# A change to a kernel

A Trainium2 kernel in raw Bass. Each change is traced through the code before it is run; then its result is given, and at the end why.

## The inputs

From the reference program:

~~~python
kernel_name = 'mk_adj_resnorm_d1_adj_r2_7bb461'
_drawn_inputs = setup_inputs
def setup_inputs(seed: int=0):
    np.random.seed(seed)
    _w = jnp.asarray
    def _rec_inputs():
        import jax
        import jax.numpy as jnp
        _gk = jax.random.key(seed)
        x = 7.22e-05 + 1 * jax.random.normal(jax.random.fold_in(_gk, 1), (16, 512, 512), jnp.float32)
        _w = (1.0 + jnp.arange(512, dtype=jnp.float32)) ** (-0.5)
        _w = _w / _w.mean()
        _pij = jnp.clip(0.0078125 * _w[:, None] * _w[None, :], 0.0, 1.0)
        _a = jax.random.uniform(jax.random.fold_in(_gk, 2), (512, 512)) < _pij
        _a = jnp.logical_or(_a, jnp.eye(512, dtype=bool))
        _af = _a.astype(jnp.float32)
        adj = _af
        return (x, adj)
    x, adj = _rec_inputs()
    def _L0_gnn_setup():
        import jax, jax.numpy as jnp
        import numpy as np
        EPS = 1e-08
        def _row_stochastic_causal(A, causal_mask):
            A = A * causal_mask
            deg = jnp.maximum(A.sum(axis=-1, keepdims=True), EPS)
            return A / deg
        key = jax.random.key(seed)
        k = jax.random.split(key, 5)
        B, N, D = (4, 1024, 512)
        s = 1.0 / np.sqrt(D)
        h = jax.random.normal(k[0], (B, N, D), dtype=jnp.float32)
        W_lang = jax.random.normal(k[1], (D, D), dtype=jnp.float32) * s
        W_grav = jax.random.normal(k[2], (D, D), dtype=jnp.float32) * s
        W_V = jax.random.normal(k[3], (D, D), dtype=jnp.float32) * s
        W_O = jax.random.normal(k[4], (D, D), dtype=jnp.float32) * s
        causal_mask = jnp.tril(jnp.ones((N, N), dtype=jnp.float32))
        gate_logit = jnp.zeros((), jnp.float32)
        log_sigma = jnp.zeros((), jnp.float32)
        return {'h': h, 'causal_mask': causal_mask, 'W_lang': W_lang, 'W_grav': W_grav, 'W_V': W_V, 'W_O': W_O, 'gate_logit': gate_logit, 'log_sigma': log_sigma}
    _L0_gnn_all = _L0_gnn_setup()
    _L0_gnn_in = {k: v for k, v in _L0_gnn_all.items() if k in ('W_lang', 'W_grav', 'W_V', 'W_O', 'gate_logit', 'log_sigma')}
    del _L0_gnn_all
    return {'x': x, 'adj': adj, 'L0_gnn_W_lang': _L0_gnn_in['W_lang'], 'L0_gnn_W_grav': _L0_gnn_in['W_grav'], 'L0_gnn_W_V': _L0_gnn_in['W_V'], 'L0_gnn_W_O': _L0_gnn_in['W_O'], 'L0_gnn_gate_logit': _L0_gnn_in['gate_logit'], 'L0_gnn_log_sigma': _L0_gnn_in['log_sigma']}
def setup_inputs(seed=0):
    import zlib
    import numpy as np
    out = dict(_drawn_inputs(seed))
    spreads = {}
    factors = {}
    for name, (base, spread) in spreads.items():
        noise = np.random.default_rng([zlib.crc32(name.encode()), seed]).standard_normal(out[name].shape)
        drawn = base * np.exp(spread * noise) if base else spread * noise
        out[name] = jnp.asarray(drawn.astype(out[name].dtype))
    for name, factor in factors.items():
        out[name] = (out[name] * factor).astype(out[name].dtype)
    return out
~~~

## The kernel

This version passes the check below. Parts that the changes do not touch are left out, as marked.

~~~python
from contextlib import ExitStack
import concourse.bass as bass
from concourse import mybir
ALU = mybir.AluOpType
ACT = mybir.ActivationFunctionType
F32 = mybir.dt.float32
F32R = mybir.dt.float32r
P = 128
EPS_DEG = 1e-8
EPS_NORM = 1e-8
EPS_LN = 1e-5
RING = 4
Q = 32
WARM_UP = 10
G_BLOCKS = [(0, 1, 2), (1, 2, 3), (2, 3), (0, 3)]
OFF_BLOCKS = [(i, j) for i in range(4) for j in G_BLOCKS[i] if j != i]
START = [(kind, k) for k in range(4) for kind in ("xT", "wgT")] + [("wlT", k) for k in range(4)]
PROLOGUE = ([("zg", k) for k in range(4)] + [("zl", k) for k in range(3)] + [("wvo", k) for k in range(4)]
            + [("zl", 3)] + [("u", k) for k in range(4)])
BATCH = ([("zg", 1, 0), ("hsq", 0, 0), ("zg", 1, 1), ("zg", 1, 2), ("zg", 1, 3), ("r", 0, 0), ("zl", 1, 0),
          ("zl", 1, 1), ("zl", 1, 2), ("zl", 1, 3), ("u", 1, 0), ("u", 1, 1), ("u", 1, 2), ("u", 1, 3)]
         + [("out", 0, i) for i in range(4)])
LAST = (BATCH[:5] + [BATCH[6], BATCH[5]] + BATCH[7:10]
# ... lines 24 to 27 left out
SPLIT = ("zg", "zl", "u", "kT")
def splits(tiles):
    return [t for t in tiles if t[0] in SPLIT]
class Stream:
    def __init__(self, names, tiles, split, first):
        self.place = {t: n for n, t in enumerate(names)}
        self.place_split = {t: n for n, t in enumerate(splits(names))}
        self.tiles, self.split, self.first = tiles, split, first
    def number(self, name):
        return self.tiles + self.place[name]
    def upto(self, name):
        return self.tiles + (self.place[name] + 1)
    def split_upto(self, name):
        return self.split + (self.place_split[name] + 1)
    def bank(self, name):
        return (self.first + self.place[name]) % RING
def graph_attention(nc, x, adj, w_lang, w_grav, w_v, w_o, gate_logit, log_sigma, out):
    B, N, D = x.shape
    T = N // P
    QN = P // Q
# ... lines 48 to 51 left out
    out_rows = out.rearrange("b (t p) d -> b t p d", p=P)
    x_blocks = x.rearrange("b (c j) (k a i) -> b a j k c i", j=Q, k=T, i=Q)
    w_o_blocks = w_o.rearrange("(c j) (k a i) -> a j k c i", j=Q, k=T, i=Q)
    def natural(w):
        return w.rearrange("(t p) d -> p t d", p=P)
    with ExitStack() as ctx:
        def sb(name, shape, dt=F32):
            return ctx.enter_context(nc.sbuf_tensor(name, shape, dt))
        def sem(name):
            return ctx.enter_context(nc.semaphore(name))
        def hi_lo(name):
            return sb(name + "_hi", [P, T, D], F32R), sb(name + "_lo", [P, T, D], F32R)
        wgT, wlT, wvo = hi_lo("wgT"), hi_lo("wlT"), hi_lo("wvo")
        xT, zg, zl, kT = hi_lo("xT"), hi_lo("zg"), hi_lo("zl"), hi_lo("kT")
# ... lines 66 to 70 left out
        al = sb("al", [P, T, N])
        mask = sb("mask", [P, T, N])
        mask_r = sb("mask_r", [P, T, N])
        off = sb("off", [P, len(OFF_BLOCKS), P])
        row = sb("row", [P, N])
        ident = sb("ident", [P, P])
        diag_out = sb("diag_out", [P, T, P], mybir.dt.bfloat16)
        hsq = sb("hsq", [P, T])
        nsq = sb("nsq", [P, T])
        wait_carrier = sb("wait_carrier", [P, 2, 2])
        hsq_wide = sb("hsq_wide", [P, P // T, T])
        r_wide = sb("r_wide", [P, P // T, T])
        nsq_max = sb("nsq_max", [P, T])
        r = sb("r", [P, T])
        sum_g = sb("sum_g", [P, T])
        sum_l = sb("sum_l", [P, T])
        deg = sb("deg", [P, 5, T])
        scale_g = sb("scale_g", [P, T])
        scale_l = sb("scale_l", [P, T])
        bn = sb("bn", [P, T, 6])
        mv = sb("mv", [P, T, 2])
        var_eps = sb("var_eps", [P, T])
        rstd = sb("rstd", [P, T])
        neg_half = sb("neg_half", [P, T])
        scal = sb("scal", [P, 12])
        gate_in, sig_in = scal[:, 0:1], scal[:, 1:2]
        gate_exp, sigma, gate_1p = scal[:, 2:3], scal[:, 3:4], scal[:, 4:5]
        w_l, w_g, sigma2, inv_sigma2 = scal[:, 5:6], scal[:, 6:7], scal[:, 7:8], scal[:, 8:9]
        wg_nat, wl_nat, wo_blocks, wv_nat, wv, woT = al, ag, mask_r, xb, u[1], kT
        y_last = xb
        g_bank = [ctx.enter_context(nc.psum_tensor(f"g_bank{i}", [P, N], F32)) for i in range(T)]
        ring = [ctx.enter_context(nc.psum_tensor(f"ring{i}", [P, N], F32)) for i in range(RING)]
        xb_loaded, y_loaded, stored = sem("xb_loaded"), sem("y_loaded"), sem("stored")
        y_last_loaded = sem("y_last_loaded")
        x0_loaded = [sem(f"x0_loaded{k}") for k in range(T)]
        wg_loaded = [sem(f"wg_loaded{k}") for k in range(T)]
        wl_loaded, wo_loaded, wv_loaded = sem("wl_loaded"), sem("wo_loaded"), sem("wv_loaded")
        adj_loaded, scalars_loaded = sem("adj_loaded"), sem("scalars_loaded")
        start_ready, start_hi, start_evacuated = sem("start_ready"), sem("start_hi"), sem("start_evacuated")
        ident_cleared, ident_ready, mask_ready = sem("ident_cleared"), sem("ident_ready"), sem("mask_ready")
        neg_half_ready, scalar_exps, scalar_step = sem("neg_half_ready"), sem("scalar_exps"), sem("scalar_step")
        wv_hi, wv_split = sem("wv_hi"), sem("wv_split")
        table_loaded = sem("table_loaded")
        whole_transposed, whole_hi, whole_split = sem("whole_transposed"), sem("whole_hi"), sem("whole_split")
        stream_ready, hi_written, evacuated = sem("stream_ready"), sem("hi_written"), sem("evacuated")
        gg_rows, gg_diag, gg_off, gg_full = sem("gg_rows"), sem("gg_diag"), sem("gg_off"), sem("gg_full")
        gg_copied, gl_copied = sem("gg_copied"), sem("gl_copied")
        gl_rows, gl_diag, gl_off, gl_full = sem("gl_rows"), sem("gl_diag"), sem("gl_off"), sem("gl_full")
        r_clamped, r_ready, mask_r_ready = sem("r_clamped"), sem("r_ready"), sem("mask_r_ready")
        first_mask_r_ready = sem("first_mask_r_ready")
        hsq_widened, r_widened = sem("hsq_widened"), sem("r_widened")
        exp_arg, exp_done, ag_masked, ag_scaled = sem("exp_arg"), sem("exp_done"), sem("ag_masked"), sem("ag_scaled")
        al_masked, k_ready = sem("al_masked"), sem("k_ready")
        deg_step = sem("deg_step")
        DEG_G, DEG_ALL = 3, 7
        bn_written, moments, var_ready, rstd_ready, y_done = (
            sem("bn_written"), sem("moments"), sem("var_ready"), sem("rstd_ready"), sem("y_done"))
        k_blocks = sem("k_blocks")
        kT_hi_written = sem("kT_hi_written")
        kT_split = sem("kT_split")
        off_stored = sem("off_stored")
        off_loaded = sem("off_loaded")
        k_turned = nc.dram_tensor("k_turned", [T, P, N], F32).ap()
# ... lines 134 to 136 left out
        off_turned = nc.dram_tensor("off_turned", [2, P, len(OFF_BLOCKS) * P], F32).ap()
        off_by_part = off_turned.rearrange("g (b j) (d r) -> g d j b r", j=Q, d=QN)
        off_wide = off[:, :, :].rearrange("p s n -> p (s n)")
        def fetch_off(engine, which, b, parts):
            g = ("g", "l").index(which)
            engine.wait_ge(off_stored, b * 32 + (g + 1) * 16)
            for d in parts:
                engine.dma_start(off_wide[d * Q:(d + 1) * Q, :].rearrange("j (b r) -> j b r", b=QN),
                                 off_by_part[g, d]).then_inc(off_loaded, 16)
        def fetch_k(engine, b, i, parts):
            engine.wait_ge(k_stored[i], b * 16 + 16)
            for d in parts:
                engine.dma_start(al[d * Q:(d + 1) * Q, i, :].rearrange("j (b r) -> j b r", b=QN),
                                 k_by_part[i, d]).then_inc(k_loaded[i], 16)
        SP_PARTS, ACT_PARTS = (0, 1), (2, 3)
        block = ctx.enter_context(nc.Block())
        def all_batches(engine, batch, last_two):
            per, per_split = len(BATCH), len(splits(BATCH))
            for b in range(B - 2):
                batch(b, b % 2, Stream(BATCH, b * per + n_pro, b * per_split + n_pro, b * per % RING))
            b = B - 2
            last_two(b, Stream(LAST, b * per + n_pro, b * per_split + n_pro, 0))
        @block.sync
        def _(sp):
            def load_blocks(tile, blocks, loaded):
                for a in range(QN):
                    sp.dma_start(tile[a * Q:(a + 1) * Q, :, :].rearrange("j k (c i) -> j k c i", i=Q),
                                 blocks[a]).then_inc(loaded, 16)
            def store_rows(b, rows=y):
                for i in range(T):
                    sp.wait_ge(y_done, b * T + (i + 1))
                    sp.dma_start(out_rows[b][i], rows[:, i, :]).then_inc(stored, 16)
            def load_residual(b):
                sp.wait_ge(stored, b * (16 * T))
                sp.dma_start(y[:, :, :], x_rows[b]).then_inc(y_loaded, 16)
            for k in range(T):
                sp.dma_start(y[:, :, k * P:(k + 1) * P], x_rows[0][:, :, k * P:(k + 1) * P])\
                    .then_inc(x0_loaded[k], 16)
            sp.dma_start(wl_nat[:, :, :], natural(w_lang)).then_inc(wl_loaded, 16)
            sp.dma_start(wv_nat[:, :, :], natural(w_v)).then_inc(wv_loaded, 16)
            load_blocks(wo_blocks, w_o_blocks, wo_loaded)
            sp.dma_start(gate_in, gate_logit.to_broadcast([P, 1])).then_inc(scalars_loaded, 16)
            sp.dma_start(sig_in, log_sigma.to_broadcast([P, 1])).then_inc(scalars_loaded, 16)
            sp.dma_start(mask[:, :, :], natural(adj)).then_inc(adj_loaded, 16)
            sp.wait_ge(wv_split, T)
            load_blocks(xb, x_blocks[1], xb_loaded)
            def turn_off(which, b, rows_done):
                g = ("g", "l").index(which)
                sp.wait_ge(rows_done, b * T + T)
                sp.dma_start(off_turned[g], off_wide).then_inc(off_stored, 16)
                fetch_off(sp, which, b, SP_PARTS)
            def turn_k(b):
                for i in range(T):
                    sp.wait_ge(k_blocks, b * T + (i + 1))
                    sp.dma_start(k_turned[i], ag[:, i, :]).then_inc(k_stored[i], 16)
                    if i:
                        fetch_k(sp, b, i - 1, SP_PARTS)
                fetch_k(sp, b, T - 1, SP_PARTS)
            def load_x(b):
                sp.wait_ge(whole_transposed, b * T)
                load_blocks(xb, x_blocks[b], xb_loaded)
            def batch(b, parity, stream):
                turn_off("g", b, gg_off)
                load_x(b + 2)
                turn_off("l", b, gl_off)
                if b:
                    load_residual(b)
                turn_k(b)
                store_rows(b)
            def last_two(b, stream):
                load_residual(b)
                sp.wait_ge(whole_transposed, b * T + 2 * T)
                sp.dma_start(y_last[:, :, :], x_rows[b + 1]).then_inc(y_last_loaded, 16)
                store_rows(b)
                store_rows(b + 1, y_last)
            all_batches(sp, batch, last_two)
            sp.wait_ge(stored, 16 * T * B)
        @block.tensor
        def _(pe):
            def claim_bank(n):
                if not isinstance(n, int) or n >= RING:
                    pe.wait_ge(evacuated, n - (RING - 1))
            def transposed(bank, blocks):
                for j, blk in enumerate(blocks):
                    last = nc.tensor.transpose(bank[:, j * P:(j + 1) * P], blk, ident[:, :])
                return last
            def product_step(psum, left, right, k):
                (lh, ll), (rh, rl) = left(k), right(k)
                nc.tensor.matmul(psum, lh, rh, start=k == 0, stop=False)
                nc.tensor.matmul(psum, lh, rl, start=False, stop=False)
                return nc.tensor.matmul(psum, ll, rh, start=False, stop=k == T - 1)
            def product(psum, left, right):
                for k in range(T):
                    last = product_step(psum, left, right, k)
                return last
            def column_block(pair, i):
                return lambda k: tuple(t[:, k, i * P:(i + 1) * P] for t in pair)
            def whole_row(pair):
                return lambda k: tuple(t[:, k, :] for t in pair)
            def project(bank, kind, i):
                if kind == "zg":
                    last = product(bank[:, :], column_block(wgT, i), whole_row(xT))
                elif kind == "zl":
                    last = product(bank[:, :], column_block(wlT, i), whole_row(xT))
                else:
                    last = product(bank[:, :], column_block(xT, i), whole_row(wvo))
                last.then_inc(stream_ready, 1)
            def gram_row(z, i, rows_done):
                step = G_BLOCKS[i][1] - G_BLOCKS[i][0]
                cols = slice(G_BLOCKS[i][0], G_BLOCKS[i][-1] + 1, step)
                psum = g_bank[i][:, :].rearrange("p (c n) -> p c n", n=P)[:, cols, :]
                right = [t[:, :, :].rearrange("p k (c n) -> p k c n", n=P) for t in z]
                product(psum, column_block(z, i), lambda k: tuple(t[:, k, cols, :] for t in right))\
                    .then_inc(rows_done, 1)
            def mirror(full):
                for s, (i, j) in enumerate(OFF_BLOCKS):
                    last = nc.tensor.transpose(g_bank[j][:, i * P:(i + 1) * P], off[:, s, :], ident[:, :])
                last.then_inc(full, 1)
            pe.wait_ge(ident_ready, 1)
            for _ in range(WARM_UP):
                nc.tensor.transpose(g_bank[0][:, 0:P], ident[:, :], ident[:, :])
            def start_tile(kind, k):
                n = START.index((kind, k))
                if n >= T:
                    pe.wait_ge(start_evacuated, n - (T - 1))
                if kind == "xT":
                    pe.wait_ge(x0_loaded[k], 16)
                elif kind == "wgT":
                    pe.wait_ge(wg_loaded[k], 16)
                elif k == 0:
                    pe.wait_ge(wl_loaded, 16)
                src = {"xT": y, "wgT": wg_nat, "wlT": wl_nat}[kind]
                transposed(g_bank[n % T], [src[:, j, k * P:(k + 1) * P] for j in range(T)]).then_inc(start_ready, 1)
            def start_zg_step(k):
                pe.wait_ge(start_evacuated, START.index(("wgT", k)) + 1)
                for i in range(T):
                    last = product_step(ring[i][:, :], column_block(wgT, i), whole_row(xT), k)
                    if k == T - 1:
                        last.then_inc(stream_ready, 1)
            for kind, k in START[:4]:
                start_tile(kind, k)
            start_zg_step(0)
            for k in range(1, T - 1):
                start_tile("xT", k + 1)
                start_tile("wgT", k + 1)
                start_zg_step(k)
            for k in range(T):
                start_tile("wlT", k)
            start_zg_step(T - 1)
            for n, (kind, i) in enumerate(PROLOGUE):
# ... lines 287 to 290 left out
                if (kind, i) == ("zl", 0):
                    pe.wait_ge(start_evacuated, len(START))
                elif (kind, i) == ("wvo", 0):
                    pe.wait_ge(wv_split, T)
                    pe.wait_ge(whole_split, T)
                elif (kind, i) == ("u", 0):
                    pe.wait_ge(evacuated, PROLOGUE.index(("wvo", T - 1)) + 1)
                if kind == "wvo":
                    product(bank[:, :], column_block(wv, i), whole_row(woT)).then_inc(stream_ready, 1)
                else:
                    project(bank, kind, i)
            class Steps:
                def __init__(self, b, stream):
                    self.b, self.stream = b, stream
                def begin(self, name):
                    claim_bank(self.stream.number(name))
                    return ring[self.stream.bank(name)]
                def gram_g(self, db, row_tiles=range(T)):
                    for i in row_tiles:
                        gram_row(zg, i, gg_rows)
                def gram_l(self, db):
                    for i in range(T):
                        pe.wait_ge(exp_arg, (self.b + db) * T + (i + 1))
                        gram_row(zl, i, gl_rows)
                def mirror_g(self, db):
                    pe.wait_ge(gg_off, (self.b + db) * T + T)
                    mirror(gg_full)
                    self.hsq_as_rows(db)
                def hsq_as_rows(self, db):
                    pe.wait_ge(hsq_widened, (self.b + db) + 1)
                    self.column_as_rows("hsq", db, hsq_wide)
                def mirror_l(self, db):
                    pe.wait_ge(gl_off, (self.b + db) * T + T)
                    mirror(gl_full)
                def r_as_rows(self, db):
                    pe.wait_ge(r_widened, (self.b + db) + 1)
                    self.column_as_rows("r", db, r_wide)
                def column_as_rows(self, kind, db, wide):
                    bank = self.begin((kind, db, 0))
                    nc.tensor.transpose(bank[:, 0:P], wide[:, :, :].rearrange("p s t -> p (s t)"), ident[:, :])\
                        .then_inc(stream_ready, 1)
                def project(self, kind, i):
                    bank = self.begin((kind, 1, i))
                    if (kind, i) == ("zg", 0):
                        pe.wait_ge(whole_split, self.b * T + 2 * T)
                    project(bank, kind, i)
                def transpose_k(self, db, i):
                    bank = self.begin(("kT", db, i))
                    pe.wait_ge(k_ready, (self.b + db) * T + (i + 1))
                    transposed(bank, [al[:, i, j * P:(j + 1) * P] for j in range(T)]).then_inc(stream_ready, 1)
                def aggregate(self, db, i, parity, by_dma=False):
                    bank = self.begin(("out", db, i))
                    if by_dma:
                        pe.wait_ge(kT_split, self.b * T + (i + 1))
                    else:
                        pe.wait_ge(evacuated, self.stream.upto(("kT", db, i)))
                    kT_i = [t[:, i, :].rearrange("p (k n) -> p k n", n=P) for t in kT]
                    product(bank[:, :], lambda k: tuple(t[:, k, :] for t in kT_i), whole_row(u[parity]))\
                        .then_inc(stream_ready, 1)
            def batch(b, parity, stream):
                s = Steps(b, stream)
                s.gram_g(0)
                s.project("zg", 0)
                s.hsq_as_rows(0)
                s.project("zg", 1)
                s.project("zg", 2)
                s.gram_l(0)
                s.project("zg", 3)
                s.r_as_rows(0)
                for i in range(T):
                    s.project("zl", i)
                for i in range(T):
                    s.project("u", i)
                for i in range(T):
                    s.aggregate(0, i, parity, by_dma=True)
            def last_two(b, stream):
# ... lines 367 to 378 left out
                s.project("u", 0)
                pe.wait_ge(evacuated, stream.upto(("zg", 1, T - 1)))
                pe.wait_ge(al_masked, b * T + T)
                s.gram_g(1, range(T - 1))
                s.transpose_k(0, 0)
# ... lines 384 to 395 left out
                s.project("u", 2)
                s.project("u", 3)
                s.transpose_k(1, 0)
                s.aggregate(0, 3, 0)
                s.transpose_k(1, 1)
                pe.wait_ge(evacuated, stream.upto(("u", 1, T - 1)))
                for i in range(T):
                    s.aggregate(1, i, 1)
                    if i + 2 < T:
                        s.transpose_k(1, i + 2)
            all_batches(pe, batch, last_two)
        @block.scalar
        def _(act):
            act.wait_ge(neg_half_ready, 1)
            nc.scalar.activation(gate_1p, neg_half[:, 0:1], ACT.Exp).then_inc(table_loaded, 1)
            for k in range(T):
                act.dma_start(wg_nat[:, :, k * P:(k + 1) * P], natural(w_grav)[:, :, k * P:(k + 1) * P])\
                    .then_inc(wg_loaded[k], 16)
            def split_hi(bank, ready, pair, i):
                act.wait_ge(stream_ready, ready)
                nc.scalar.activation(pair[0][:, i, :], bank[:, :], ACT.Copy).then_inc(hi_written, 1)
            def whole_hi_part(b, k, pair):
                act.wait_ge(whole_transposed, b * T + (k + 1))
                nc.scalar.activation(pair[0][:, k, :], whole[:, k % 2, :], ACT.Copy).then_inc(whole_hi, 1)
            for n, (kind, k) in enumerate(START):
                act.wait_ge(start_ready, n + 1)
                nc.scalar.activation({"xT": xT, "wgT": wgT, "wlT": wlT}[kind][0][:, k, :], g_bank[n % T][:, :],
                                     ACT.Copy).then_inc(start_hi, 1)
            for n, (kind, i) in enumerate(PROLOGUE):
                split_hi(ring[n % RING], n + 1, {"zg": zg, "zl": zl, "wvo": wvo, "u": u[0]}[kind], i)
                if (kind, i) == ("zg", T - 1):
                    act.wait_ge(wv_loaded, 16)
                    for k in range(T):
                        nc.scalar.activation(wv[0][:, k, :], wv_nat[:, k, :], ACT.Copy).then_inc(wv_hi, 1)
                        if k:
                            whole_hi_part(0, k - 1, woT)
                    whole_hi_part(0, T - 1, woT)
                    act.wait_ge(scalars_loaded, 32)
                    nc.scalar.activation(gate_exp, gate_in, ACT.Exp, scale=-1.0).then_inc(scalar_exps, 1)
                    nc.scalar.activation(sigma, sig_in, ACT.Exp).then_inc(scalar_exps, 1)
            for k in range(T):
                whole_hi_part(1, k, xT)
            act.wait_ge(scalar_step, 5)
            class Steps:
                def __init__(self, b, stream):
                    self.b, self.stream = b, stream
                def hi(self, kind, db, i, pair):
                    name = (kind, db, i)
                    split_hi(ring[self.stream.bank(name)], self.stream.upto(name), pair, i)
                def hi_k(self, i):
                    act.wait_ge(k_loaded[i], self.b * (16 * QN) + 16 * QN)
                    nc.scalar.activation(kT[0][:, i, :].rearrange("p (k b i) -> p k b i", k=T, i=Q),
                                         al[:, i, :].rearrange("p (b k i) -> p k b i", k=T, i=Q), ACT.Copy)\
                        .then_inc(kT_hi_written, 1)
                def copy_off(self, db, diag_read, done, row_tiles=range(T)):
                    for i in row_tiles:
                        mine = [s for s, (a, _) in enumerate(OFF_BLOCKS) if a == i]
                        j0 = OFF_BLOCKS[mine[0]][1]
                        act.wait_ge(diag_read, (self.b + db) * T + (i + 1))
                        nc.scalar.activation(off[:, mine[0]:mine[-1] + 1, :],
                                             g_bank[i][:, j0 * P:(j0 + len(mine)) * P]
                                             .rearrange("p (c n) -> p c n", n=P), ACT.Copy).then_inc(done, 1)
                def copy_mirrors(self, which, done, banks):
                    act.wait_ge(off_loaded, self.b * (32 * QN) + (16 * QN) * (("g", "l").index(which) + 1))
                    mirrored = off_wide.rearrange("p (b s i) -> p s b i", b=QN, i=Q)
                    for j in banks:
                        mine = [s for s, (_, c) in enumerate(OFF_BLOCKS) if c == j]
                        i0 = OFF_BLOCKS[mine[0]][0]
                        nc.scalar.activation(
                            g_bank[j][:, i0 * P:(i0 + len(mine)) * P].rearrange("p (s b i) -> p s b i", b=QN, i=Q),
                            mirrored[:, mine[0]:mine[-1] + 1, :, :], ACT.Copy).then_inc(done, 1)
                def widen(self, db, ready, count, col, wide, done):
                    act.wait_ge(ready, count)
                    nc.scalar.activation(wide[:, :, :], col[:, :].unsqueeze(1).to_broadcast([P, P // T, T]),
                                         ACT.Copy).then_inc(done, 1)
                def widen_hsq(self, db):
                    self.widen(db, gg_diag, (self.b + db) * T + T, hsq, hsq_wide, hsq_widened)
                def widen_r(self, db):
                    self.widen(db, r_ready, (self.b + db) + 1, r, r_wide, r_widened)
                def exp(self, db, i):
                    act.wait_ge(exp_arg, (self.b + db) * T + (i + 1))
                    nc.scalar.activation(ag[:, i, :], ag[:, i, :], ACT.Exp, scale=inv_sigma2).then_inc(exp_done, 1)
                def scale_ag(self, db, row_tiles=range(T)):
                    act.wait_ge(deg_step, (self.b + db) * DEG_ALL + DEG_G)
                    for i in row_tiles:
                        nc.scalar.activation(ag[:, i, :], ag[:, i, :], ACT.Copy, scale=scale_g[:, i:i + 1])\
                            .then_inc(ag_scaled, 1)
            def batch(b, parity, stream):
                s = Steps(b, stream)
                s.widen_hsq(0)
                s.hi("zg", 1, 0, zg)
                fetch_off(act, "g", s.b, ACT_PARTS)
                s.hi("zg", 1, 1, zg)
                s.copy_mirrors("g", gg_copied, range(T))
                s.exp(0, 0)
                s.hi("zg", 1, 2, zg)
                s.exp(0, 1)
                s.exp(0, 2)
                s.exp(0, 3)
                s.widen_r(0)
                s.scale_ag(0, range(1))
                s.hi("zg", 1, 3, zg)
                fetch_off(act, "l", s.b, ACT_PARTS)
                s.scale_ag(0, range(1, T))
                s.hi("zl", 1, 0, zl)
                s.copy_mirrors("l", gl_copied, range(T))
                for i in range(1, T):
                    s.hi("zl", 1, i, zl)
                s.hi("u", 1, 0, u[1 - parity])
                fetch_k(act, b, 0, ACT_PARTS)
                fetch_k(act, b, 1, ACT_PARTS)
                s.hi("u", 1, 1, u[1 - parity])
                fetch_k(act, b, 2, ACT_PARTS)
                s.hi_k(0)
                fetch_k(act, b, 3, ACT_PARTS)
                s.hi("u", 1, 2, u[1 - parity])
                s.hi_k(1)
                s.hi("u", 1, 3, u[1 - parity])
                s.hi_k(2)
                s.hi_k(3)
                for k in range(T):
                    whole_hi_part(b + 2, k, xT)
# ... lines 518 to 549 left out
                s.hi("u", 1, 1, u[1])
                s.hi("u", 1, 2, u[1])
                s.hi("u", 1, 3, u[1])
                s.hi("kT", 1, 0, kT)
                for i in range(1, T):
                    s.hi("kT", 1, i, kT)
            all_batches(act, batch, last_two)
        @block.vector
        def _(dve):
            def split_lo(bank, hi_count, pair, i):
                dve.wait_ge(hi_written, hi_count)
                nc.vector.tensor_tensor(pair[1][:, i, :], bank[:, :], pair[0][:, i, :].bitcast(F32),
                                        ALU.subtract).then_inc(evacuated, 1)
            def whole_transpose(b, k, blocks):
                if k >= 2:
                    dve.wait_ge(whole_split, b * T + (k - 1))
                elif not isinstance(b, int) or b > 0:
                    dve.wait_ge(whole_split, (b - 1) * T + (k + 3))
                nc.vector.transpose(whole[:, k % 2, :], blocks[:, k, :]).then_inc(whole_transposed, 1)
            def whole_lo_part(b, k, pair):
                dve.wait_ge(whole_hi, b * T + (k + 1))
                nc.vector.tensor_tensor(pair[1][:, k, :], whole[:, k % 2, :], pair[0][:, k, :].bitcast(F32),
                                        ALU.subtract).then_inc(whole_split, 1)
            def x_transpose(b, k):
                if k == 0:
                    dve.wait_ge(xb_loaded, b * (16 * QN))
                whole_transpose(b, k, xb)
            for n, (kind, k) in enumerate(START):
                pair = {"xT": xT, "wgT": wgT, "wlT": wlT}[kind]
                dve.wait_ge(start_hi, n + 1)
                nc.vector.tensor_tensor(pair[1][:, k, :], g_bank[n % T][:, :], pair[0][:, k, :].bitcast(F32),
                                        ALU.subtract).then_inc(start_evacuated, 1)
            for n, (kind, i) in enumerate(PROLOGUE):
                if (kind, i) == ("u", 2):
# ... lines 584 to 594 left out
                if (kind, i) == ("zl", 0):
                    dve.wait_ge(table_loaded, 1)
                    dve.wait_ge(scalar_exps, 2)
                    nc.vector.tensor_scalar_add(gate_1p, gate_exp, 1.0).then_inc(scalar_step, 1)
                    nc.vector.tensor_tensor(sigma2, sigma, sigma, ALU.mult).then_inc(scalar_step, 1)
                    dve.wait_ge(scalar_step, 2)
                    nc.vector.reciprocal(w_l, gate_1p).then_inc(scalar_step, 1)
                    nc.vector.reciprocal(inv_sigma2, sigma2).then_inc(scalar_step, 1)
                    dve.wait_ge(scalar_step, 4)
                    nc.vector.tensor_scalar(w_g, w_l, -1.0, 1.0, ALU.mult, ALU.add).then_inc(scalar_step, 1)
            for k in range(T):
                whole_lo_part(1, k, xT)
# ... lines 607 to 611 left out
            class Steps:
                def __init__(self, b, stream):
                    self.b, self.stream = b, stream
                def rows(self, db, i):
                    return (self.b + db) * T + (i + 1)
                def lo(self, kind, db, i, pair):
                    name = (kind, db, i)
                    split_lo(ring[self.stream.bank(name)], self.stream.split_upto(name), pair, i)
# ... lines 620 to 647 left out
                def exponents_row(self, db):
                    self.repeat_row("hsq", db)
                    self.exponents_full(db)
                def exponents_full(self, db):
                    dve.wait_ge(gg_full, db + 1)
                    dve.wait_ge(evacuated, self.stream.upto(("hsq", db, 0)))
                def mask_ag(self, db, i):
                    dve.wait_ge(exp_done, self.rows(db, i))
                    nc.vector.scalar_tensor_tensor(
                        out=ag[:, i, :], in0=ag[:, i, :], scalar=1.0, in1=mask[:, i, :],
                        op0=ALU.min, op1=ALU.mult, accum_out=sum_g[:, i:i + 1]).then_inc(ag_masked, 1)
# ... lines 659 to 666 left out
                def clamp_norms(self, db):
                    dve.wait_ge(gl_diag, self.rows(db, T - 1))
                    nc.vector.tensor_scalar_max(nsq_max[:, :], nsq[:, :], EPS_NORM * EPS_NORM)\
                        .then_inc(r_clamped, 1)
                def scale_first_mask(self, db):
                    dve.wait_ge(evacuated, self.stream.upto(("r", db, 0)))
                    nc.vector.tensor_tensor(mask_r[:, 0, :], mask[:, 0, :], row[:, :], ALU.mult)\
                        .then_inc(first_mask_r_ready, 1)
# ... lines 675 to 702 left out
                def combine(self, db, i):
                    dve.wait_ge(ag_scaled, self.rows(db, i))
                    nc.vector.scalar_tensor_tensor(
                        out=al[:, i, :], in0=al[:, i, :], scalar=scale_l[:, i:i + 1], in1=ag[:, i, :],
                        op0=ALU.mult, op1=ALU.add).then_inc(k_ready, 1)
                def turn_k(self, i):
                    dve.wait_ge(k_ready, self.rows(0, i))
                    nc.vector.transpose(ag[:, i, :].rearrange("p (d k i) -> p k d i", d=QN, i=Q), al[:, i, :])\
                        .then_inc(k_blocks, 1)
                def lo_k(self, i):
                    dve.wait_ge(kT_hi_written, self.rows(0, i))
                    nc.vector.tensor_tensor(kT[1][:, i, :].rearrange("p (k b i) -> p k b i", k=T, i=Q),
                                            al[:, i, :].rearrange("p (b k i) -> p k b i", k=T, i=Q),
                                            kT[0][:, i, :].bitcast(F32).rearrange("p (k b i) -> p k b i", k=T, i=Q),
                                            ALU.subtract).then_inc(kT_split, 1)
                def y(self, db):
                    return y_last if db else y
                def residual(self, db, i):
                    name, y_b = ("out", db, i), self.y(db)
                    if i == 0:
                        if db:
                            dve.wait_ge(y_last_loaded, 16)
                        else:
                            dve.wait_ge(y_loaded, self.b * 16)
                    dve.wait_ge(stream_ready, self.stream.upto(name))
                    nc.vector.tensor_tensor(y_b[:, i, :], ring[self.stream.bank(name)][:, :], y_b[:, i, :], ALU.add)\
                        .then_inc(evacuated, 1)
                def row_sums(self, db, i):
                    y_b = self.y(db)
                    dve.wait_ge(evacuated, self.stream.upto(("out", db, i)))
                    nc.vector.bn_stats(bn[:, i, :], y_b[:, i, :]).then_inc(bn_written, 1)
                def statistics(self, db, i):
                    dve.wait_ge(mask_ready, 1)
                    dve.wait_ge(bn_written, self.rows(db, i))
                    nc.vector.bn_aggr(mv[:, i, :], bn[:, i, :]).then_inc(moments, 1)
                    dve.wait_ge(moments, self.rows(db, i))
                    nc.vector.tensor_scalar_add(var_eps[:, i:i + 1], mv[:, i, 1:2], EPS_LN).then_inc(var_ready, 1)
                def normalise(self, db, i):
                    dve.wait_ge(rstd_ready, self.rows(db, i))
                    nc.vector.tensor_scalar(self.y(db)[:, i, :], self.y(db)[:, i, :], mv[:, i, 0:1], rstd[:, i:i + 1],
                                            ALU.subtract, ALU.mult).then_inc(y_done, 1)
            def batch(b, parity, stream):
                s = Steps(b, stream)
                u_next = u[1 - parity]
                s.diagonals(0, gg_rows, 0.5, hsq, gg_diag, turned=gg_off)
                s.lo("zg", 1, 0, zg)
                s.repeat_row("hsq", 0)
                s.lo("zg", 1, 1, zg)
# ... lines 751 to 814 left out
            def last_two(b, stream):
# ... lines 816 to 888 left out
                s.lo("kT", 1, 1, kT)
                s.row_sums(0, 3)
                s.statistics(0, 2)
                s.statistics(0, 3)
                s.normalise(0, 2)
                s.normalise(0, 3)
                for i in range(T):
                    s.residual(1, i)
                    s.row_sums(1, i)
                    if i + 2 < T:
                        s.lo("kT", 1, i + 2, kT)
                    s.statistics(1, i)
                    if i:
                        s.normalise(1, i - 1)
                s.normalise(1, T - 1)
            all_batches(dve, batch, last_two)
        @block.gpsimd
        def _(pool):
            nc.gpsimd.memset(neg_half[:, :], -0.5).then_inc(neg_half_ready, 1)
            nc.gpsimd.memset(ident[:, :], 0.0).then_inc(ident_cleared, 1)
            pool.wait_ge(ident_cleared, 1)
            nc.gpsimd.affine_select(out=ident[:, :], in_=ident[:, :], compare_op=ALU.not_equal, fill=1.0, base=0,
                                    pattern=[[-1, P]], channel_multiplier=1).then_inc(ident_ready, 1)
            for k in range(T):
                pool.wait_ge(wv_hi, k + 1)
                nc.gpsimd.tensor_tensor(wv[1][:, k, :], wv_nat[:, k, :], wv[0][:, k, :].bitcast(F32),
                                        ALU.subtract).then_inc(wv_split, 1)
            pool.wait_ge(adj_loaded, 16)
            nc.gpsimd.affine_select(out=mask[:, :, :], in_=mask[:, :, :], compare_op=ALU.not_equal, fill=0.0,
                                    base=0, pattern=[[P, T], [-1, N]], channel_multiplier=1).then_inc(mask_ready, 1)
            pool.wait_ge(neg_half_ready, 1)
            pool.wait_ge(mask_ready, 1)
            def inverse_norms(b):
                pool.wait_ge(r_clamped, b + 1)
                nc.gpsimd.tensor_tensor(r[:, :], nsq_max[:, :], neg_half[:, :], ALU.pow).then_inc(r_ready, 1)
            def scale_mask(stream, db, first=0):
                pool.wait_ge(evacuated, stream.upto(("r", db, 0)))
                for i in range(first, T):
                    nc.gpsimd.tensor_tensor(mask_r[:, i, :], mask[:, i, :], row[:, :], ALU.mult)\
                        .then_inc(mask_r_ready, 1)
            def inverse_deviations(b, row_tiles=range(T)):
                for i in row_tiles:
                    pool.wait_ge(var_ready, b * T + (i + 1))
                    nc.gpsimd.tensor_tensor(rstd[:, i:i + 1], var_eps[:, i:i + 1], neg_half[:, 0:1], ALU.pow)\
                        .then_inc(rstd_ready, 1)
            def batch(b, parity, stream):
                inverse_norms(b)
                scale_mask(stream, 0)
                inverse_deviations(b)
            def last_two(b, stream):
                inverse_norms(b)
                scale_mask(stream, 0)
                inverse_deviations(b, range(2))
                inverse_norms(b + 1)
                scale_mask(stream, 1, first=1)
                inverse_deviations(b, [2, 3])
                inverse_deviations(b + 1)
            all_batches(pool, batch, last_two)
_INS = ["x", "adj", "L0_gnn_W_lang", "L0_gnn_W_grav", "L0_gnn_W_V", "L0_gnn_W_O", "L0_gnn_gate_logit",
        "L0_gnn_log_sigma"]
def kernel(**inputs):
# ... lines 950 to 955 left out
    for name in _INS:
# ... lines 957 to 960 left out
        args.append(nc.dram_tensor(f"in_{name}_dram", a.shape, _mybir.dt.from_np(a.dtype), kind="ExternalInput").ap())
    shape = arrays["in_x_dram"].shape
    args.append(nc.dram_tensor("out_0_dram", shape, _mybir.dt.float32, kind="ExternalOutput").ap())
# ... lines 964 to 967 left out
~~~

## The check

Each version is built for the chip and then run in the instruction-level simulator with its race detector on. The run must end, and the outputs must be finite and agree with the reference within bounds. A version can fail by a data race, a semaphore race, a deadlock, NaN or inf, wrong values, a read of memory that it has not written, or a refusal by the build. The simulator fills memory that was never written with NaN and refuses most reads of bytes that still belong to an earlier tile. The race detector takes semaphore waits and drains, with what follows from them, as order. Queue order serves between TensorE's matmuls and transposes, except in the row-tile case below; on another engine it does not order a compute instruction's write after an earlier compute instruction's read, whatever the distance. It also counts as data races, when nothing orders them, two engines on one PSUM bank and 32-partition quadrant, reads included; two matmuls from different row tiles of one tiling mode into one bank and quadrant; and two Pool instructions in which different Q7 cores both read or both write the same 16 partitions, the cores being counted from each operand's start partition. A wait on an engine's compute instruction covers its earlier compute instructions. Most reads of SBUF or PSUM bytes last written under another tensor's name are refused, padding included.

## Change 1, to the kernel above

~~~diff
--- before.py
+++ after.py
@@ -11,7 +11,7 @@
 EPS_LN = 1e-5
 RING = 4
 Q = 32
-WARM_UP = 10
+WARM_UP = 7
 G_BLOCKS = [(0, 1, 2), (1, 2, 3), (2, 3), (0, 3)]
 OFF_BLOCKS = [(i, j) for i in range(4) for j in G_BLOCKS[i] if j != i]
 START = [(kind, k) for k in range(4) for kind in ("xT", "wgT")] + [("wlT", k) for k in range(4)]
@@ -74,6 +74,7 @@
         off = sb("off", [P, len(OFF_BLOCKS), P])
         row = sb("row", [P, N])
         ident = sb("ident", [P, P])
+        zeros = sb("zeros", [P, P])
         diag_out = sb("diag_out", [P, T, P], mybir.dt.bfloat16)
         hsq = sb("hsq", [P, T])
         nsq = sb("nsq", [P, T])
@@ -88,6 +89,7 @@
         scale_g = sb("scale_g", [P, T])
         scale_l = sb("scale_l", [P, T])
         bn = sb("bn", [P, T, 6])
+        bn_halves = sb("bn_halves", [P, 2, 6])
         mv = sb("mv", [P, T, 2])
         var_eps = sb("var_eps", [P, T])
         rstd = sb("rstd", [P, T])
@@ -108,6 +110,7 @@
         adj_loaded, scalars_loaded = sem("adj_loaded"), sem("scalars_loaded")
         start_ready, start_hi, start_evacuated = sem("start_ready"), sem("start_hi"), sem("start_evacuated")
         ident_cleared, ident_ready, mask_ready = sem("ident_cleared"), sem("ident_ready"), sem("mask_ready")
+        zeros_ready = sem("zeros_ready")
         neg_half_ready, scalar_exps, scalar_step = sem("neg_half_ready"), sem("scalar_exps"), sem("scalar_step")
         wv_hi, wv_split = sem("wv_hi"), sem("wv_split")
         table_loaded = sem("table_loaded")
@@ -123,6 +126,7 @@
         al_masked, k_ready = sem("al_masked"), sem("k_ready")
         deg_step = sem("deg_step")
         DEG_G, DEG_ALL = 3, 7
+        half_ready, half_added, half_done = sem("half_ready"), sem("half_added"), sem("half_done")
         bn_written, moments, var_ready, rstd_ready, y_done = (
             sem("bn_written"), sem("moments"), sem("var_ready"), sem("rstd_ready"), sem("y_done"))
         k_blocks = sem("k_blocks")
@@ -149,6 +153,10 @@
                 engine.dma_start(al[d * Q:(d + 1) * Q, i, :].rearrange("j (b r) -> j b r", b=QN),
                                  k_by_part[i, d]).then_inc(k_loaded[i], 16)
         SP_PARTS, ACT_PARTS = (0, 1), (2, 3)
+        def store_last_half(engine, h):
+            c = slice(h * (D // 2), (h + 1) * (D // 2))
+            engine.wait_ge(half_done, h + 1)
+            engine.dma_start(out_rows[B - 1][T - 1][:, c], y_last[:, T - 1, c]).then_inc(stored, 16)
         block = ctx.enter_context(nc.Block())
         def all_batches(engine, batch, last_two):
             per, per_split = len(BATCH), len(splits(BATCH))
@@ -162,8 +170,8 @@
                 for a in range(QN):
                     sp.dma_start(tile[a * Q:(a + 1) * Q, :, :].rearrange("j k (c i) -> j k c i", i=Q),
                                  blocks[a]).then_inc(loaded, 16)
-            def store_rows(b, rows=y):
-                for i in range(T):
+            def store_rows(b, rows=y, row_tiles=range(T)):
+                for i in row_tiles:
                     sp.wait_ge(y_done, b * T + (i + 1))
                     sp.dma_start(out_rows[b][i], rows[:, i, :]).then_inc(stored, 16)
             def load_residual(b):
@@ -208,9 +216,10 @@
                 sp.wait_ge(whole_transposed, b * T + 2 * T)
                 sp.dma_start(y_last[:, :, :], x_rows[b + 1]).then_inc(y_last_loaded, 16)
                 store_rows(b)
-                store_rows(b + 1, y_last)
+                store_rows(b + 1, y_last, range(T - 1))
+                store_last_half(sp, 0)
             all_batches(sp, batch, last_two)
-            sp.wait_ge(stored, 16 * T * B)
+            sp.wait_ge(stored, 16 * (T * B + 1))
         @block.tensor
         def _(pe):
             def claim_bank(n):
@@ -252,9 +261,10 @@
                 for s, (i, j) in enumerate(OFF_BLOCKS):
                     last = nc.tensor.transpose(g_bank[j][:, i * P:(i + 1) * P], off[:, s, :], ident[:, :])
                 last.then_inc(full, 1)
+            pe.wait_ge(zeros_ready, 1)
+            for _ in range(WARM_UP):
+                nc.tensor.matmul(g_bank[0][:, 0:P], zeros[:, :], zeros[:, :], start=True, stop=True)
             pe.wait_ge(ident_ready, 1)
-            for _ in range(WARM_UP):
-                nc.tensor.transpose(g_bank[0][:, 0:P], ident[:, :], ident[:, :])
             def start_tile(kind, k):
                 n = START.index((kind, k))
                 if n >= T:
@@ -273,9 +283,21 @@
                     last = product_step(ring[i][:, :], column_block(wgT, i), whole_row(xT), k)
                     if k == T - 1:
                         last.then_inc(stream_ready, 1)
+            def start_zg_first():
+                xh, xl = (t[:, 0, :] for t in xT)
+                wh, wl = (t[:, 0, :] for t in wgT)
+                pe.wait_ge(start_hi, START.index(("wgT", 0)) + 1)
+                for i in range(T):
+                    nc.tensor.matmul(ring[i][:, :], wh[:, i * P:(i + 1) * P], xh, start=True, stop=False)
+                pe.wait_ge(start_evacuated, START.index(("xT", 0)) + 1)
+                for i in range(T):
+                    nc.tensor.matmul(ring[i][:, :], wh[:, i * P:(i + 1) * P], xl, start=False, stop=False)
+                pe.wait_ge(start_evacuated, START.index(("wgT", 0)) + 1)
+                for i in range(T):
+                    nc.tensor.matmul(ring[i][:, :], wl[:, i * P:(i + 1) * P], xh, start=False, stop=False)
             for kind, k in START[:4]:
                 start_tile(kind, k)
-            start_zg_step(0)
+            start_zg_first()
             for k in range(1, T - 1):
                 start_tile("xT", k + 1)
                 start_tile("wgT", k + 1)
@@ -347,6 +369,15 @@
                     kT_i = [t[:, i, :].rearrange("p (k n) -> p k n", n=P) for t in kT]
                     product(bank[:, :], lambda k: tuple(t[:, k, :] for t in kT_i), whole_row(u[parity]))\
                         .then_inc(stream_ready, 1)
+                def aggregate_halves(self, db, i, parity):
+                    banks = self.begin(("out", db, i)), g_bank[0]
+                    pe.wait_ge(evacuated, self.stream.upto(("kT", db, i)))
+                    pe.wait_ge(al_masked, (self.b + db) * T + T)
+                    kT_i = [t[:, i, :].rearrange("p (k n) -> p k n", n=P) for t in kT]
+                    for h in range(2):
+                        c = slice(h * (D // 2), (h + 1) * (D // 2))
+                        product(banks[h][:, c], lambda k: tuple(t[:, k, :] for t in kT_i),
+                                lambda k: tuple(t[:, k, c] for t in u[parity])).then_inc(half_ready, 1)
             def batch(b, parity, stream):
                 s = Steps(b, stream)
                 s.gram_g(0)
@@ -399,10 +430,11 @@
                 s.aggregate(0, 3, 0)
                 s.transpose_k(1, 1)
                 pe.wait_ge(evacuated, stream.upto(("u", 1, T - 1)))
-                for i in range(T):
+                for i in range(T - 1):
                     s.aggregate(1, i, 1)
                     if i + 2 < T:
                         s.transpose_k(1, i + 2)
+                s.aggregate_halves(1, T - 1, 1)
             all_batches(pe, batch, last_two)
         @block.scalar
         def _(act):
@@ -418,18 +450,19 @@
                 act.wait_ge(whole_transposed, b * T + (k + 1))
                 nc.scalar.activation(pair[0][:, k, :], whole[:, k % 2, :], ACT.Copy).then_inc(whole_hi, 1)
             for n, (kind, k) in enumerate(START):
+                if (kind, k) == ("wlT", 0):
+                    act.wait_ge(wv_loaded, 16)
+                    for row_tile in range(T):
+                        nc.scalar.activation(wv[0][:, row_tile, :], wv_nat[:, row_tile, :], ACT.Copy)\
+                            .then_inc(wv_hi, 1)
                 act.wait_ge(start_ready, n + 1)
                 nc.scalar.activation({"xT": xT, "wgT": wgT, "wlT": wlT}[kind][0][:, k, :], g_bank[n % T][:, :],
                                      ACT.Copy).then_inc(start_hi, 1)
             for n, (kind, i) in enumerate(PROLOGUE):
                 split_hi(ring[n % RING], n + 1, {"zg": zg, "zl": zl, "wvo": wvo, "u": u[0]}[kind], i)
                 if (kind, i) == ("zg", T - 1):
-                    act.wait_ge(wv_loaded, 16)
                     for k in range(T):
-                        nc.scalar.activation(wv[0][:, k, :], wv_nat[:, k, :], ACT.Copy).then_inc(wv_hi, 1)
-                        if k:
-                            whole_hi_part(0, k - 1, woT)
-                    whole_hi_part(0, T - 1, woT)
+                        whole_hi_part(0, k, woT)
                     act.wait_ge(scalars_loaded, 32)
                     nc.scalar.activation(gate_exp, gate_in, ACT.Exp, scale=-1.0).then_inc(scalar_exps, 1)
                     nc.scalar.activation(sigma, sig_in, ACT.Exp).then_inc(scalar_exps, 1)
@@ -553,6 +586,7 @@
                 s.hi("kT", 1, 0, kT)
                 for i in range(1, T):
                     s.hi("kT", 1, i, kT)
+                store_last_half(act, 1)
             all_batches(act, batch, last_two)
         @block.vector
         def _(dve):
@@ -574,6 +608,7 @@
                 if k == 0:
                     dve.wait_ge(xb_loaded, b * (16 * QN))
                 whole_transpose(b, k, xb)
+            nc.vector.memset(zeros[:, :], 0.0).then_inc(zeros_ready, 1)
             for n, (kind, k) in enumerate(START):
                 pair = {"xT": xT, "wgT": wgT, "wlT": wlT}[kind]
                 dve.wait_ge(start_hi, n + 1)
@@ -741,6 +776,27 @@
                     dve.wait_ge(rstd_ready, self.rows(db, i))
                     nc.vector.tensor_scalar(self.y(db)[:, i, :], self.y(db)[:, i, :], mv[:, i, 0:1], rstd[:, i:i + 1],
                                             ALU.subtract, ALU.mult).then_inc(y_done, 1)
+                def half(self, db, h):
+                    return self.y(db)[:, T - 1, h * (D // 2):(h + 1) * (D // 2)]
+                def residual_half(self, db, h):
+                    bank = (ring[self.stream.bank(("out", db, T - 1))], g_bank[0])[h]
+                    dve.wait_ge(half_ready, h + 1)
+                    nc.vector.tensor_tensor(self.half(db, h), bank[:, h * (D // 2):(h + 1) * (D // 2)],
+                                            self.half(db, h), ALU.add).then_inc(half_added, 1)
+                def row_sums_half(self, db, h):
+                    dve.wait_ge(half_added, h + 1)
+                    nc.vector.bn_stats(bn_halves[:, h, :], self.half(db, h)).then_inc(bn_written, 1)
+                def statistics_of_halves(self, db):
+                    i = T - 1
+                    dve.wait_ge(bn_written, self.rows(db, i) + 1)
+                    nc.vector.bn_aggr(mv[:, i, :], bn_halves[:, :, :]).then_inc(moments, 1)
+                    dve.wait_ge(moments, self.rows(db, i))
+                    nc.vector.tensor_scalar_add(var_eps[:, i:i + 1], mv[:, i, 1:2], EPS_LN).then_inc(var_ready, 1)
+                def normalise_half(self, db, h):
+                    i = T - 1
+                    dve.wait_ge(rstd_ready, self.rows(db, i))
+                    nc.vector.tensor_scalar(self.half(db, h), self.half(db, h), mv[:, i, 0:1], rstd[:, i:i + 1],
+                                            ALU.subtract, ALU.mult).then_inc(half_done, 1)
             def batch(b, parity, stream):
                 s = Steps(b, stream)
                 u_next = u[1 - parity]
@@ -892,7 +948,7 @@
                 s.statistics(0, 3)
                 s.normalise(0, 2)
                 s.normalise(0, 3)
-                for i in range(T):
+                for i in range(T - 1):
                     s.residual(1, i)
                     s.row_sums(1, i)
                     if i + 2 < T:
@@ -900,7 +956,14 @@
                     s.statistics(1, i)
                     if i:
                         s.normalise(1, i - 1)
-                s.normalise(1, T - 1)
+                s.residual_half(1, 0)
+                s.normalise(1, T - 2)
+                s.row_sums_half(1, 0)
+                s.residual_half(1, 1)
+                s.row_sums_half(1, 1)
+                s.statistics_of_halves(1)
+                for h in range(2):
+                    s.normalise_half(1, h)
             all_batches(dve, batch, last_two)
         @block.gpsimd
         def _(pool):
~~~

### Trace

1. Hunks in order.
- WARM_UP 10→7.
- New SBUF `zeros` [128,128] and `bn_halves` [128,2,6].
- New semaphores `zeros_ready`, `half_ready`, `half_added`, `half_done`.
- `store_last_half` stores half a row tile, +16 on `stored`.
- `store_rows` gains `row_tiles`; SP stores tiles 0..2 of the last batch plus half 0; the final total becomes 16*(T*B+1).
- PE warm-up uses matmuls of `zeros` into `g_bank[0]`; `ident_ready` is waited after them.
- `start_zg_first` replaces `start_zg_step(0)`: ring banks, `start_hi`, `start_evacuated`.
- `aggregate_halves` writes the ring bank and `g_bank[0]`.
- ACT makes `wv[0]` before ("wlT",0), and later stores half 1.
- DVE memsets `zeros`; the last row tile is added, summed and normalised by halves.

2. Space. The pairs wgT, wlT, wvo, xT, zg, zl, kT and two u take 9*16384 = 147456 bytes. Supposing ag, y, xb are 8192 each and `whole` 4096 (their lines 66 to 70 are left out), the sum is 176128. al, mask, mask_r add 24576; off has 6 blocks, 3072; row 2048; ident and zeros 1024; diag_out 1024; the two wide tiles 1024: 208896. Small tiles, rounded up to 32 bytes each, add about 736: 209632. The Trainium skill's SBUF page gives about 208 KiB usable, 212992. About 3.3 KiB remains, with the left-out lines as the only uncertainty.

3. Warm-up. Who writes `zeros`? `nc.vector.memset(zeros[:, :], 0.0).then_inc(zeros_ready, 1)` sits first on DVE with no wait, and PE waits for 1. The operands are fp32 in SBUF, the output 128 columns in one PSUM bank. `start_tile("xT",0)` then writes `g_bank[0]` on the same engine with all 128 rows, so TensorE order serves. `ident` is read first in `start_tile`, after `pe.wait_ge(ident_ready, 1)`.

4. `start_zg_first`. START begins (xT,0), (wgT,0), so the waits are start_hi>=2, start_evacuated>=1, start_evacuated>=2. ACT increments `start_hi` in START order, so 2 means both hi tiles of k=0. DVE's first increment is xT lo, its second wgT lo. Each term is read after its own wait. Could the accumulation break? Each ring[i] gets start=True once, then two start=False matmuls; k=1 uses `start=k == 0`, false. The four groups are in four banks, so no clear reaches another group. k=3 increments `stream_ready` four times, as before.

5. `wv` moved. ACT waits `wv_loaded` 16 before reading `wv_nat` (xb). SP issues that DMA before any of its own waits, so ACT cannot stick there. Destination `u[1]` hi has no earlier user in the printed lines; `hi("u",1,...)` comes later. Pool takes `wv_hi` 1..4, writes wv lo, and `wv_split` reaches 4 earlier; SP then refills xb. Are all readers of xb done? ACT's copies are covered through `wv_hi`, Pool's through `wv_split` itself. PE still waits `wv_split` T before wvo.

6. The remaining ACT loop is `whole_hi_part(0, k, woT)` for k 0..3, each waiting `whole_transposed` k+1. DVE's transpose of k=2 waits `whole_split` 1, which needs `whole_hi` 1, and that needs only transpose 0. No cycle comes from dropping the interleaved wv copies. The DVE lines 584 to 594 that place the transposes are left out. Pool reaches the mask select sooner, still behind `adj_loaded`.

7. `aggregate_halves(1, 3, 1)`. `begin(("out",1,3))` needs tile n-4 evacuated. From PE's emission order the tail is out0, kT2, out1, kT3, out2, out3, so n-4 is kT2, whose lo increment DVE issues at i=0. The later wait for kT3 is met by DVE's i=1 trip. DVE blocks only afterwards, on `half_ready` 1, so no cycle forms.

8. Is `g_bank[0]` free? PE waits `al_masked` (b+1)*T+T = B*T, all rows of the last batch. The printed reuse before `gram_g(1, range(T-1))` relies on the same semaphore at b*T+T; mask_al itself is left out. PE has also already waited for `k_ready` B*T in transpose_k(1,3), and combine, which gives k_ready, follows use of the gram data in al. Earlier ACT reads of that bank precede `gl_off`, which PE awaits in mirror_l.

9. Bank conflict between halves? h=0 fills ring columns 0:256 and increments `half_ready`; h=1 fills `g_bank[0]` columns 256:512. DVE reads the ring after 1 and `g_bank[0]` after 2. The PSUM page of the Trainium skill makes start clear a whole bank's bits; the separate banks make that harmless, and DVE's ring read does not meet PE's writes.

10. DVE tail. The loop handles i=0..2, with normalise 0 and 1, lo of kT2 and kT3. Then residual_half 0, normalise(1,2), sums 0, residual_half 1, sums 1. `bn_written` before the tail is (B-1)*4+3; two increments give B*4+1, equal to `rows(1,3)+1`. `half_added` is waited at 1 and 2, covering both in-place adds before bn_stats. `moments` reaches B*4 = rows(1,3). Pool's `var_ready` wait at (b+1)*4+4 is met, and `rstd_ready` follows.

11. Write-after-read on one DVE queue. mv[:,3] was read by normalise(0,3); the bn_written wait is on later DVE instructions and so covers it. normalise_half overwrites what bn_stats read; the same wait precedes it. var_eps[:,3] was read by Pool for batch b, and normalise(0,3) waited for that rstd. rstd[:,3] is rewritten by Pool only after var_ready, which lies behind normalise(0,3).

12. Values. bn_stats on 256 elements writes a 6-value record each; bn_aggr over [P,2,6] combines equal counts, giving the mean and variance of 512. `bn_halves` is fully written before it is read. y_last tile 3 came from the DMA awaited by `y_last_loaded` at i=0. Each half adds the same columns of psum and residual.

13. Stores. `y_done` ends at B*4-1; SP's last wait on it is (B-1)*4+3, equal. Half 0 waits half_done 1 on SP, half 1 waits 2 on ACT. `stored` is 16*(4B-1)+32 = 16*(4B+1), the constant waited for. Could ACT's +16 meet the earlier `load_residual` wait at 64*b? It depends on half_done 2, which lies behind residual(0,0) and hence `y_loaded` b*16, issued after that wait. No ambiguity.

14. Weighing: every new count closes. The riskiest access is the half-1 product into `g_bank[0]`, closed by `pe.wait_ge(al_masked, (self.b + db) * T + T)`. The residual doubts are the left-out mask_al lines and SBUF space. The forecast is a pass.

Verdict before the run: it passes the check (chance of passing: 88 in 100).

### Result

The version passed the check. It also gave the right result on a Trainium2 chip.

## Why change 1 passed

A near version failed with a data race:

~~~text
PsumBankConflict: PSUM bank conflict (core 0): DVE READ(ring3) and the earlier PE WRITE(ring3) both use PSUM bank 7, partitions 0-31, and nothing orders them: the earlier instruction is PE instruction #4811 and engine DVE is only synchronized with PE instructions through #4799.
Prior Instruction I-6046 :  PE Matmult out=[dt.float32@ring3_set+256:[[512, 128], [1, 256]]] in=[dt.float32r@u_odd_hi_set+1792:[[2048, 128], [1, 256]], dt.float32r@kT_lo_set+1920:[[2048, 128], [1, 128]]] start_tensor_calc=False stop_tensor_calc=True tile_size=(128, 128) tile_position=(0, 0)  update:S[half_ready]++1
[cut]
~~~

From that version to this one:

~~~diff
--- before.py
+++ after.py
@@ -371,10 +371,11 @@
                         .then_inc(stream_ready, 1)
                 def aggregate_halves(self, db, i, parity):
-                    bank = self.begin(("out", db, i))
+                    banks = self.begin(("out", db, i)), g_bank[0]
                     pe.wait_ge(evacuated, self.stream.upto(("kT", db, i)))
+                    pe.wait_ge(al_masked, (self.b + db) * T + T)
                     kT_i = [t[:, i, :].rearrange("p (k n) -> p k n", n=P) for t in kT]
                     for h in range(2):
                         c = slice(h * (D // 2), (h + 1) * (D // 2))
-                        product(bank[:, c], lambda k: tuple(t[:, k, :] for t in kT_i),
+                        product(banks[h][:, c], lambda k: tuple(t[:, k, :] for t in kT_i),
                                 lambda k: tuple(t[:, k, c] for t in u[parity])).then_inc(half_ready, 1)
             def batch(b, parity, stream):
@@ -779,5 +780,5 @@
                     return self.y(db)[:, T - 1, h * (D // 2):(h + 1) * (D // 2)]
                 def residual_half(self, db, h):
-                    bank = ring[self.stream.bank(("out", db, T - 1))]
+                    bank = (ring[self.stream.bank(("out", db, T - 1))], g_bank[0])[h]
                     dve.wait_ge(half_ready, h + 1)
                     nc.vector.tensor_tensor(self.half(db, h), bank[:, h * (D // 2):(h + 1) * (D // 2)],
~~~

The easiest place to break is the last row tile of the last batch. Here DVE adds half 0 to the residual while PE still computes half 1. The deciding rule is that two engines may not touch one PSUM bank and quadrant unordered, even at disjoint columns. It comes from the check's text and from the Trainium skill's PSUM page, which calls this a hardware error.

The near version put both halves in `bank = self.begin(("out", db, i))`. `half_ready` at 1 covers only the first product. Its message says DVE is synchronized through PE instruction #4799, while the unordered write is #4811. The gap of 12 is the three matmuls for each of four k in the second product. The write starts at `ring3_set+256`.

Here `banks = self.begin(("out", db, i)), g_bank[0]` sends half 1 to another bank, and DVE picks the same one through `[h]`. DVE reads `g_bank[0]` only after `half_ready` reaches 2.

The new bank's earlier users must be finished. `pe.wait_ge(al_masked, (self.b + db) * T + T)` orders PE after the `al_masked` increments for all rows of the last batch. The body of mask_al is not printed, and no run shows the version without this wait.

The trace in hindsight. The forecast was right. Step 9 decided it: half 0 is in the ring bank, half 1 in `g_bank[0]`, so "DVE's ring read does not meet PE's writes". Step 8 closed the reuse of `g_bank[0]`, though it rested on the left-out mask_al and on a mirror_l call in last_two that is not printed. Recounted, 209632 bytes, 4B+1 for `bn_written` and 16*(4B+1) for `stored` all stand. The pass settles the doubt over SBUF space, which step 2 based on supposed sizes for left-out tiles, and the doubt over mask_al.

To carry over. When one product is split so that another engine can read the first part early, check that the parts lie in different PSUM banks or different 32-partition quadrants, since disjoint columns do not separate them. Then check that a wait covers the last users of the bank borrowed for the second part.
